# A change to a kernel

A Trainium2 kernel in raw Bass. Each change is traced through the code before it is run; then its result is given, and at the end why.

## The inputs

From the reference program:

~~~python
kernel_name = 'mk_seq_postln_d1_jaxref_r4_94e149'
~~~

The reference program's inputs, by name, type and shape:

~~~text
L0_attn_x: float32 [16, 1024, 256]
L0_attn_qW: float32 [4, 64, 64]
L0_attn_qb: float32 [4, 64]
L0_attn_kW: float32 [4, 64, 64]
L0_attn_kb: float32 [4, 64]
L0_attn_vW: float32 [4, 64, 64]
L0_attn_vb: float32 [4, 64]
L0_attn_oW: float32 [4, 64, 64]
L0_attn_ob: float32 [4, 64]
L0_attn_J: float32 [256]
L0_ffn_router_w: float32 [16, 256]
L0_ffn_correction_bias: float32 [16]
L0_ffn_gate_w: float32 [16, 256, 64]
L0_ffn_up_w: float32 [16, 256, 64]
L0_ffn_down_w: float32 [16, 64, 256]
L0_ffn_shared_gate_w: float32 [512, 256]
L0_ffn_shared_up_w: float32 [512, 256]
L0_ffn_shared_down_w: float32 [256, 512]
~~~

## The kernel

This version passes the check below. Parts that the changes do not touch are left out, as marked.

~~~python
from contextlib import ExitStack
import concourse.bass as bass
import numpy as np
from concourse import mybir
ALU = mybir.AluOpType
ACT = mybir.ActivationFunctionType
F32 = mybir.dt.float32
F16 = mybir.dt.float16
BF16 = mybir.dt.bfloat16
AX = mybir.AxisListType.X
P = 128
B, T, D = 16, 1024, 256
HEADS, DH, COMP = 16, 16, 64
NHG = 4
ST = T // P
QS = 256.0
SIGN = {(1, 0): -1.0, (2, 0): -1.0, (3, 0): -1.0, (2, 1): -1.0, (3, 2): -1.0, (1, 3): -1.0}
NTOK = B * T
TB = 512
NTB = NTOK // TB
SUB = TB // P
E, EH, HS = 16, 64, 512
# ... lines 23 to 25 left out
XS = 256.0
RSQRT = ("x", "half", "y0", "u1", "v1", "y1", "u2", "v2", "y2", "u3", "v3", "y3")
def rsqrt(dve, V, S, rnd, last, y, x, u, eps, scale):
    def step(ins):
        ins.then_inc(S.sem, 1)
    I32 = mybir.dt.int32
    S.wait(dve, rnd, last)
    step(V.tensor_scalar(u, x, eps, scale, ALU.add, ALU.mult))
    S.wait(dve, rnd, "x")
    step(V.tensor_scalar(y.bitcast(I32), u.bitcast(I32), 1, None, ALU.logical_shift_right))
    S.wait(dve, rnd, "half")
    step(V.tensor_scalar(y.bitcast(I32), y.bitcast(I32), -1.0, float(0x5f3759df), ALU.mult, ALU.add))
    for n in (1, 2, 3):
        S.wait(dve, rnd, f"y{n - 1}")
        step(V.tensor_tensor(x, y, y, ALU.mult))
        S.wait(dve, rnd, f"u{n}")
        step(V.scalar_tensor_tensor(out=x, in0=x, scalar=-0.5, in1=u, op0=ALU.mult, op1=ALU.mult))
        S.wait(dve, rnd, f"v{n}")
        step(V.scalar_tensor_tensor(out=y, in0=x, scalar=1.5, in1=y, op0=ALU.add, op1=ALU.mult))
class Steps:
    def __init__(self, sem, names):
        self.sem, self.at, self.n = sem, {s: i + 1 for i, s in enumerate(names)}, len(names)
    def wait(self, eng, rnd, step):
        eng.wait_ge(self.sem, rnd * self.n + self.at[step])
# ... lines 50 to 56 left out
def attention(nc, x, qW, qb, kW, kb, vW, vb, oW, ob, J, x1):
    xrows = x.rearrange("b t d -> (b t) d")
    with ExitStack() as ctx:
        def sb(name, shape, dt=F32):
            return ctx.enter_context(nc.sbuf_tensor(name, shape, dt))
        def sem(name):
            return ctx.enter_context(nc.semaphore(name))
        qk = sb("qk", [P, 2, 2, HEADS // 2, T], F16)
        vall = sb("v_all", [P, 2, ST, D])
        vstat = sb("v_stat", [P, ST, 4, 2, DH])
        prob = sb("prob", [P, 8, T])
        osb = sb("osb", [P, T])
        onorm = sb("o_norm", [P, T])
        rden = sb("rden", [P, 2, 16])
# ... lines 71 to 78 stand in the diff
        qkn = sb("qkn", [P, 2, 4, COMP])
        n2 = sb("n2", [P, 2, COMP])
# ... lines 81 to 87 stand in the diff
        bqkv = sb("bqkv", [P, 3, D])
        bo = sb("bo", [P, D])
        id32 = sb("id32", [P, P])
        jt = sb("jt", [P, 4])
        st6 = sb("st6", [P, ST, 6])
        mv = sb("mv", [P, ST, 2])
        rstd = sb("rstd", [P, ST])
        ru = sb("ru", [P, ST])
        spare = sb("spare", [P, 1])
        pspare = sb("pspare", [P, ST])
        base = prob[:, 0:3, :].rearrange("p a b -> p (a b)")
        wbase = base[:, 0:768].rearrange("p (m w o) -> p m w o", m=3, w=4)
        wobase = base[:, 768:1024].rearrange("p (w o) -> p w o", w=4)
        bbase = base[:, 1024:2048].rearrange("p (m w o) -> p m w o", m=4, w=4)
# ... lines 102 to 112 stand in the diff
        pool_setup = sem("pool_setup")
        dve_setup = sem("dve_setup")
        act_setup = sem("act_setup")
        w_max = sem("w_max")
        x_loaded = sem("x_loaded")
        y_loaded = sem("y_loaded")
        y_biased = sem("y_biased")
        x1_stored = sem("x1_stored")
        scores_done = sem("scores_done")
# ... lines 122 to 141 stand in the diff
        def each_iteration(eng, prologue, body, tail, batch_end=lambda b, par: None):
            def batch(b, par, edge):
                for hg in range(NHG):
                    body(b * 4 + hg, hg, b, par, edge)
                batch_end(b, par)
            prologue()
            batch(0, 0, "first")
# ... lines 149 to 151 left out
            batch(B - 3, 1, "")
            batch(B - 2, 0, "last but one")
            batch(B - 1, 1, "last")
            tail()
        def products(hg, b, edge):
            if edge == "first" and hg < 2:
                return None, None
# ... lines 159 to 167 stand in the diff
            def load_x(w):
                if not (isinstance(w, int) and w == 0):
                    PL_X.wait(sp, w - 1, "lo")
                sp.dma_start(xt[:], xrows[bass.ds(w * 2 * P, 2 * P), :].rearrange("(k p) d -> p k d", p=P)).then_inc(x_loaded, 16)
            def turn_x(w, k):
# ... lines 173 to 182 stand in the diff
                sp.dma_start_transpose(qk[:, par, :, :, s * P:s * P + P].rearrange("p m a t -> p (m a) t"),
                                       parts[:, k].rearrange("p m h s d -> p (m h s d)")).then_inc(turned[k], 16)
            def prologue():
                load_x(0)
                for m, v in enumerate((qb, kb, vb, ob)):
                    sp.dma_start(bbase[:, m], v.partition_broadcast(P)).then_inc(w_loaded, 16)
                for j in range(4):
                    for second in range(2):
                        r = 32 * j + DH * second
                        sp.dma_start(wobase[r:r + DH], oW[:, DH * j:DH * j + DH].rearrange("w d o -> d w o")).then_inc(wo_loaded, 16)
# ... lines 193 to 198 left out
            def body(g, hg, b, par, edge):
# ... lines 200 to 203 left out
                if hg == 0:
                    if edge != "first":
                        sp.wait_ge(x1_stored, b * 16)
                    sp.dma_start(ysb[:, par], token_tiles(xrows, b)).then_inc(y_loaded, 16)
# ... lines 208 to 212 left out
            def store(b, par):
                DV_LN.wait(sp, b, f"out{ST - 1}")
                sp.dma_start(token_tiles(x1, b), ysb[:, par]).then_inc(x1_stored, 16)
            def batch_end(b, par):
                if isinstance(b, int) and b == 0:
                    sp.sem_inc(x1_stored, 16)
                else:
                    store(b - 1, 1 - par)
            def tail():
                store(B - 1, 1)
                sp.wait_ge(x1_stored, 16 * (B + 1))
            each_iteration(sp, prologue, body, tail, batch_end)
        @block.gpsimd
        def _(pool):
            link, count = small_math(pool, nc, pool_setup)
            link(nc.gpsimd.memset(id32[:], 0.0))
            link(nc.gpsimd.affine_select(out=id32[:], in_=id32[:], compare_op=ALU.not_equal, fill=1.0, base=0,
# ... lines 230 to 243 stand in the diff
            split_x(1, 1)
            link(nc.gpsimd.memset(rows4[:], 1.0))
            link(nc.gpsimd.affine_select(out=rows4[:], in_=rows4[:], compare_op=ALU.is_ge, fill=0.0, base=0,
                                         pattern=[[-32, 4]], channel_multiplier=1))
            link(nc.gpsimd.affine_select(out=rows4[:], in_=rows4[:], compare_op=ALU.is_ge, fill=0.0, base=DH - 1,
                                         pattern=[[32, 4]], channel_multiplier=-1))
            link(nc.gpsimd.tensor_tensor(rows4[:, 0:2], rows4[:, 0:2], rows4[:, 2:4], ALU.add))
# ... lines 251 to 254 left out
            pool.wait_ge(w_loaded, 16 * NW)
            pool.wait_ge(wo_loaded, 16 * 8)
            for i in range(4):
                for o in range(4):
                    minus = (i, o) in SIGN
                    cols = slice(o * COMP, o * COMP + COMP)
# ... lines 261 to 264 left out
                    if i == 0:
                        nc.gpsimd.tensor_copy(bo[:, cols], src).then_inc(pool_setup, 1)
                    else:
                        nc.gpsimd.tensor_tensor(bo[:, cols], bo[:, cols], src, ALU.subtract if minus else ALU.add).then_inc(pool_setup, 1)
# ... lines 269 to 275 left out
            pool.wait_ge(dve_setup, DVE_SETUP)
            def stage_v(g, hg, par, s, first):
                if not first:
                    pool.wait_ge(pv_done, (g - 1) * 2 * ST + 2 * s + 2)
# ... lines 280 to 282 left out
            def body(g, hg, b, par, edge):
                if hg == 0:
                    DV_V.wait(pool, b * ST + ST - 1, "v")
# ... lines 286 to 289 left out
                if hg == 0:
                    pool.wait_ge(y_loaded, b * 16 + 16)
                    for s in range(ST):
                        nc.gpsimd.tensor_tensor(ysb[:, par, s], ysb[:, par, s], bo[:], ALU.add).then_inc(y_biased, 1)
            each_iteration(pool, lambda: None, body, lambda: None)
        @block.scalar
        def _(act):
            for m, w in enumerate((qW, kW, vW)):
                for half in range(2):
                    act.dma_start(wbase[64 * half:64 * half + 64, m], w.rearrange("w d o -> d w o")).then_inc(w_loaded, 16)
            act.wait_ge(dve_setup, J_REDUCED)
# ... lines 301 to 306 stand in the diff
                    if n % 2 == 0 and not (hg == 0 and edge == "first" and n < 8):
                        act.wait_ge(pv_done, g * 2 * ST + n // 2 - 3)
                    if hg == 0 and edge == "first" and n == 0:
                        act.wait_ge(pool_setup, POOL_SETUP)
                    nc.scalar.activation(prob[:, n % 8, :], psS[:, n % 2, :], ACT.Exp,
                                         scale=DH ** -0.5 / (QS * QS)).then_inc(exp_done, 1)
            each_iteration(act, lambda: None, body, lambda: None)
        @block.vector
        def _(dve):
# ... lines 316 to 325 left out
            def step(S, ins):
                ins.then_inc(S.sem, 1)
# ... lines 328 to 337 left out
            def unscale_of_x(w, k):
                DV_S.wait(dve, w, "pow")
                step(DV_S, V.tensor_scalar(xun[:, k], xpow[:, k], wun[:, 0:1], None, ALU.mult))
                step(DV_S, V.tensor_scalar(xunv[:, k], xpow[:, k], wunv[:, 0:1], None, ALU.mult))
            scale_of_x(0, 0)
            V.memset(vstat[:], 1.0).then_inc(dve_setup, 1)
            c[0] += 1
            dve.wait_ge(act_setup, 1)
            link(V.tensor_reduce(jt[:, 0:1], jk, AX, ALU.add))
# ... lines 347 to 357 stand in the diff
                    else:
# ... lines 359 to 368 stand in the diff
            link(V.tensor_scalar(ones, ones, ec, None, ALU.mult))
            dve.wait_ge(w_max, 2)
            link(V.tensor_scalar(wun[:], wall[:], 1e-15, 2.0 ** -10, ALU.max, ALU.mult))
            link(V.tensor_scalar(wun[:].bitcast(mybir.dt.int32), wun[:].bitcast(mybir.dt.int32), 0x7f800000, None, ALU.bitwise_and))
            link(V.reciprocal(wpow[:], wun[:]))
            link(V.tensor_scalar(hi, flat, wpow[:, 0:1], None, ALU.mult))
            link(V.scalar_tensor_tensor(out=lo, in0=flat, scalar=wpow[:, 0:1], in1=hi, op0=ALU.mult, op1=ALU.subtract))
            link(V.tensor_tensor(wunv[:], wun[:], ec, ALU.mult))
            assert c[0] == DVE_SETUP, c[0]
            dve.sem_inc(proj_added, 1)
            unscale_of_x(0, 0)
# ... lines 380 to 395 stand in the diff
                step(S, V.tensor_tensor(qkn[:], qkb[:], qkb[:], ALU.mult))
                S.wait(dve, u, "sq")
                step(S, V.tensor_tensor(qkn[:, :, 0:2], qkn[:, :, 0:2], qkn[:, :, 2:4], ALU.add))
                S.wait(dve, u, "n2a")
                step(S, V.tensor_tensor(n2[:], qkn[:, :, 0], qkn[:, :, 1], ALU.add))
            def inverse_norms(u):
                rsqrt(dve, V, S, u, "n2", rn[:], n2[:], nu[:], 1e-6, 1.0 / (QS * QS))
            def normalise(u, buf, free):
                S.wait(dve, u, RSQRT[-1])
                for_m = rn[:].unsqueeze(2).to_broadcast([P, 2, 4, COMP])
                step(S, V.tensor_tensor(qkn[:], qkb[:], for_m, ALU.mult))
                S.wait(dve, u, "norm")
                q, k = by_head(qkn, 0), by_head(qkn, 1)
                if free is not None:
                    dve.wait_ge(turned[buf], free)
                step(S, V.tensor_copy(parts[:, buf, 0, :, 0, :], q))
                step(S, V.tensor_copy(parts[:, buf, 1, :, 0, :], k))
            def low_parts(u, buf):
                q, k = by_head(qkn, 0), by_head(qkn, 1)
                S.wait(dve, u, "qhi")
                step(S, V.tensor_tensor(parts[:, buf, 0, :, 2, :], q, parts[:, buf, 0, :, 0, :], ALU.subtract))
                S.wait(dve, u, "khi")
                step(S, V.tensor_tensor(parts[:, buf, 1, :, 1, :], k, parts[:, buf, 1, :, 0, :], ALU.subtract))
                S.wait(dve, u, "qlo")
                step(S, V.tensor_copy(parts[:, buf, 0, :, 1:4:2, :], parts[:, buf, 0, :, 0:4:2, :]))
                S.wait(dve, u, "klo")
                step(S, V.tensor_copy(parts[:, buf, 1, :, 2:4, :], parts[:, buf, 1, :, 0:2, :]))
            def norm(g, second):
                N = DV_NORM
                def turn(h):
                    dve.wait_ge(pv_done, g * 2 * ST + 2 * ST - 1 + h)
# ... lines 427 to 429 left out
                def divide(h):
                    cols = slice(512 * h, 512 * h + 512)
                    turned = osb[:, cols].rearrange("p (b r) -> p b r", r=32)
                    mine = onorm[:, cols].rearrange("p (b r) -> p b r", r=32)[:, :, DH * second:DH * second + DH]
                    N.wait(dve, g, f"o{h}")
                    step(N, V.reciprocal(rden[:, h], turned[:, :, DH]))
                    N.wait(dve, g, f"r{h}")
                    step(N, V.tensor_tensor(mine, turned[:, :, 0:DH], rden[:, h].unsqueeze(2).to_broadcast([P, 16, DH]), ALU.mult))
                    if second:
# ... lines 439 to 449 stand in the diff
                    step(DV_LN, V.bn_stats(st6[:, s, :], ysb[:, par, s, :]))
            def ln_mean(n):
                DV_LN.wait(dve, n, f"stats{ST - 1}")
                V.memset(spare[:], 0.0)
                for s in range(ST):
# ... lines 455 to 457 left out
            def ln_out(n, par, tiles=range(ST)):
                DV_LN.wait(dve, n, RSQRT[-1])
                for s in tiles:
                    step(DV_LN, V.tensor_scalar(ysb[:, par, s, :], ysb[:, par, s, :], mv[:, s, 0:1], rstd[:, s:s + 1],
                                                ALU.subtract, ALU.mult))
            def prologue():
                for u in range(ST):
                    k, w = u % 2, u // 2
# ... lines 466 to 482 stand in the diff
                def scale_next():
                    if pairs_ahead(hg, edge):
                        scale_of_x(g + 5, 1 - hg % 2)
                        unscale_of_x(g + 5, 1 - hg % 2)
# ... lines 487 to 526 stand in the diff
                ln_stats(B - 1, 1)
                ln_mean(B - 1)
                ln_rstd(B - 1)
                ln_out(B - 1, 1)
# ... lines 531 to 558 stand in the diff
                n = 4 * s + j
                if not (first and n < 2):
                    pe.wait_ge(exp_done, g * 32 + n - 1)
                pair, h = hg * 2 + j % 2, j // 2
                for e in range(2):
                    r = slice(64 * e, 64 * e + 64)
                    mm = pe.matmul(psS[:, n % 2, 512 * e:512 * e + 512], qk[r, par, 1, pair, P * s:P * s + P],
                                   qk[r, par, 0, pair, 512 * h:512 * h + 512], start=True, stop=True, tile_position=(64 * e, 0))
                mm.then_inc(scores_done, 1)
            def pv(g, s, h):
# ... lines 569 to 571 left out
                if s == 0 and not (isinstance(g, int) and g == 0):
                    DV_NORM.wait(pe, g - 1, f"o{h}")
                for j in range(4):
                    mm = pe.matmul(psO[32 * j:32 * j + 32, h, :], vstat[:, s, j].rearrange("p a d -> p (a d)"),
                                   prob[:, (4 * s + 2 * h + j // 2) % 8, 512 * (j % 2):512 * (j % 2) + 512], start=(s == 0), stop=(s == ST - 1),
                                   tile_position=(0, 32 * j))
# ... lines 578 to 645 stand in the diff
                    for k in range(2):
                        pe.wait_ge(turned[k], 16 * (b * 4 + 4))
                for s in range(ST):
                    for j in range(4):
                        scores(g, hg, par, s, j, first)
                        if j == 1 and not (first and s == 0):
# ... lines 652 to 657 left out
                        if j in (0, 2):
                            filler(g, hg, b, edge, 2 * s + j // 2)
            def tail():
# ... lines 661 to 668 stand in the diff
POOL_IDS = 2
POOL_SETUP = POOL_IDS + 8 + 4 * 8 + 1
def feed_forward(nc, x1, rw, cb, gw, uw, dw, sgw, suw, sdw, out):
    with ExitStack() as ctx:
        def sb(name, shape, dt=F32):
            return ctx.enter_context(nc.sbuf_tensor(name, shape, dt))
        def ps(name, shape):
            return ctx.enter_context(nc.psum_tensor(name, shape, F32))
        def sem(name):
            return ctx.enter_context(nc.semaphore(name))
# ... lines 679 to 699 left out
        xT = sb("xTb", [P, 2, 2, TB])
# ... lines 701 to 732 left out
        pool_setup, pe_setup, dve_setup = sem("fpool_setup"), sem("fpe_setup"), sem("fdve_setup")
# ... lines 734 to 736 left out
        PE_F = Steps(sem("pe_front"), ["x0", "x1", "logits", "comb"])
        AC_F = Steps(sem("act_front"), ["x0", "h0", "x1", "h1", "sigmoid"])
        DV_X = Steps(sem("fdve_x"), ["l0", "l1"])
# ... lines 740 to 743 left out
        DV_F = Steps(sem("dve_front"), RSTEPS)
        PE_C = Steps(sem("pe_chunk"), [f"{n}{c}" for c in range(CH) for n in ("gate", "up", "comb")[:3 if c < CR else 2]])
# ... lines 746 to 748 left out
        DV_C = Steps(sem("dve_chunk"), [f"{n}{c}" for c in range(CH) for n in ("g", "u", "h")[:3 if c < CR else 2]])
        DV_L = Steps(sem("dve_lnb"), ["y"] + [f"s{i}" for i in range(SUB)] + [f"a{i}" for i in range(SUB)] + [*RSQRT]
# ... lines 751 to 754 left out
        def tiles(eng, prologue, main, tail):
# ... lines 756 to 762 left out
        def rows(a, i):
            return a[bass.ds(i * TB, TB), :].rearrange("(s p) d -> p s d", p=P)
        def step(S, ins):
            ins.then_inc(S.sem, 1)
# ... lines 767 to 769 left out
        def _(sp):
            def load(i, k):
                sp.dma_start(xb[:, k], rows(x1, i)).then_inc(x_loaded[k], 16)
            def prologue():
                load(0, 0)
                sp.dma_start(rl[0:E], rw).then_inc(shared_loaded, 16)
                sp.dma_start(cbias[:], cb.partition_broadcast(P)).then_inc(shared_loaded, 16)
                for half in range(2):
                    sp.dma_start(wg[:, half, 0:CR, :].rearrange("p c (e h) -> p (c e) h", e=2),
                                 gw[:, P * half:P * half + P, :].rearrange("e c h -> c e h")).then_inc(loads[0], 16)
                sp.dma_start(wd[:, 0:CR, :], dw.rearrange("(c e) h o -> (e h) c o", e=2)).then_inc(loads[2], 16)
                sp.sem_inc(stored, 16)
            def store(i):
                DV_L.wait(sp, i, f"n{SUB - 1}")
                sp.dma_start(rows(out, i), y[:]).then_inc(stored, 16)
            def main(i, k, edge):
                if edge != "last":
                    if edge != "first":
                        DV_L.wait(sp, i - 1, "y")
# ... lines 789 to 791 left out
            def tail():
                store(NTB - 1)
                sp.wait_ge(stored, 16 * (NTB + 1))
            tiles(sp, prologue, main, tail)
        @block.gpsimd
        def _(pool):
# ... lines 798 to 812 left out
            pool.wait_ge(dve_setup, MAXIMA)
            nc.gpsimd.partition_all_reduce(wall[:], wmax[:], P, bass.bass_isa.ReduceOp.max).then_inc(wmax_all, 1)
        @block.scalar
        def _(act):
            def front(i, k, what):
# ... lines 818 to 821 left out
                else:
                    PE_F.wait(act, i, "logits")
                    step(AC_F, nc.scalar.activation(sc[:].rearrange("p s e -> p (s e)"), psF[:, 0:SUB * E], ACT.Sigmoid,
                                                    scale=1.0 / XS))
# ... lines 826 to 830 left out
            def prologue():
                for src, dst in ((sgw, sgl), (suw, sul), (sdw, sdl)):
                    act.dma_start(dst[:], src.rearrange("(s p) d -> p s d", p=P)).then_inc(shared_loaded, 16)
                for half in range(2):
                    act.dma_start(wu[:, half, 0:CR, :].rearrange("p c (e h) -> p (c e) h", e=2),
                                  uw[:, P * half:P * half + P, :].rearrange("e c h -> c e h")).then_inc(loads[1], 16)
                for what in range(3):
                    front(0, 0, what)
                act.wait_ge(dve_setup, SCALES)
                for m in range(3):
                    nc.scalar.activation(wh[:, m, 0], wf[:, m], ACT.Identity, scale=wscale[:, m:m + 1]).then_inc(high_setup, 1)
            def main(i, k, edge):
                for c in range(CH):
# ... lines 844 to 848 left out
                    nc.scalar.activation(sig[:, c % 2, :], psG[:, c % 2, :], ACT.Sigmoid,
                                         scale=unscale[:, 0:1]).then_inc(sig_done, 1)
# ... lines 851 to 858 left out
        def _(dve):
            V = nc.vector
            banks = [psG[:, 0], psG[:, 1], psU[:, 0], psU[:, 1], psD[:, 0], psD[:, 1]]
            dsts = [wg[:, 0, CR:], wg[:, 1, CR:], wu[:, 0, CR:], wu[:, 1, CR:], wd[:, CR:, 0:P], wd[:, CR:, P:2 * P]]
            for n, (bank, dst) in enumerate(zip(banks, dsts)):
                dve.wait_ge(pe_setup, n + 2)
                V.tensor_copy(dst, bank.rearrange("p (s t) -> p s t", t=P)).then_inc(dve_setup, 1)
                if n == 0:
                    V.tensor_copy(wr[:], psC[:, 0:2 * E].rearrange("p (a e) -> p a e", a=2)).then_inc(dve_setup, 1)
            def find_maxima(*matrices):
                dve.wait_ge(dve_setup, NS)
                for m in matrices:
                    dve.wait_ge(loads[m], 16 * NLOADS[m])
                    V.tensor_reduce(wmax[:, m:m + 1], wf[:, m], AX, ALU.max, apply_absolute_value=True).then_inc(dve_setup, 1)
            def scale_weights():
                done = MAXIMA
                def link(ins):
                    nonlocal done
                    ins.then_inc(dve_setup, 1)
                    done += 1
                    dve.wait_ge(dve_setup, done)
# ... lines 880 to 890 left out
                for m in range(3):
                    dve.wait_ge(high_setup, m + 1)
                    V.scalar_tensor_tensor(out=wh[:, m, 1], in0=wf[:, m], scalar=wscale[:, m:m + 1], in1=wh[:, m, 0],
                                           op0=ALU.mult, op1=ALU.subtract).then_inc(dve_setup, 1)
# ... lines 895 to 898 left out
            def low(i, c):
                dve.wait_ge(high_done, i * CH + c + 1)
                V.tensor_tensor(hid16[:, c % 4, 1, :], hid[:, c % 2, :], hid16[:, c % 4, 0, :], ALU.subtract).then_inc(low_done, 1)
# ... lines 902 to 960 left out
            def combine(i, k):
# ... lines 962 to 966 left out
                DV_F.wait(dve, i, "r1")
# ... lines 968 to 1055 left out
        def _(pe):
            pe.wait_ge(pool_setup, FPOOL_SETUP)
            pe.wait_ge(shared_loaded, 16 * 5)
            for a in range(2):
                mm = pe.transpose(psC[:, E * a:E * a + E], rl[0:E, P * a:P * a + P], id32[0:E, 0:E])
            mm.then_inc(pe_setup, 1)
            for src, dst in ((sgl, psG), (sul, psU)):
                for a in range(2):
                    for s in range(CS):
                        mm = pe.transpose(dst[:, a, P * s:P * s + P], src[:, s, P * a:P * a + P], id32[:])
                    mm.then_inc(pe_setup, 1)
            for r in range(2):
                for s in range(CS):
                    mm = pe.transpose(psD[:, r, P * s:P * s + P], sdl[:, r, P * s:P * s + P], id32[:])
                mm.then_inc(pe_setup, 1)
            def front_x(i, k, a, load):
# ... lines 1072 to 1075 left out
                for s in range(SUB):
                    mm = pe.transpose(psF[:, P * s:P * s + P], xb[:, k, s, P * a:P * a + P], id32[:])
                step(PE_F, mm)
            def front_logits(i, k):
                AC_F.wait(pe, i, "h1")
                for s in range(SUB):
                    for a in range(2):
                        mm = pe.matmul(psF[:, E * s:E * s + E], xT[:, k, a, P * s:P * s + P], wr[:, a, :], start=(a == 0), stop=(a == 1))
                step(PE_F, mm)
            def front_comb(i, k):
                DV_F.wait(pe, i, "c3")
                for s in range(SUB):
                    mm = pe.transpose(psFh[:, P * s:P * s + P], comb[:, s, :], idb[:])
                step(PE_F, mm)
            def gate_up(i, k, c, edge):
                for w_, ps_, name in ((wg16, psG, "gate"), (wu16, psU, "up")):
# ... lines 1092 to 1096 left out
                    for a in range(2):
                        for wp, xp in ((0, 0), (0, 1), (1, 0)):
                            mm = pe.matmul(ps_[:, c % 2, :], w_[:, wp, a, c, :], xT16[:, k, xp, a, :],
# ... lines 1100 to 1109 left out
            def down(i, c, first_tile):
                pe.wait_ge(low_done, i * CH + c + 1)
                if c == 0 and first_tile:
                    pe.wait_ge(dve_setup, SCALES + 3)
                elif c == 0:
                    DV_L.wait(pe, i - 1, "y")
                for s in range(SUB):
                    for hp, wp in ((0, 0), (0, 1), (1, 0)):
                        mm = pe.matmul(psD[:, s // 2, D * (s % 2):D * (s % 2) + D], hid16[:, c % 4, hp, P * s:P * s + P],
# ... lines 1119 to 1153 left out
MAXIMA = 7 + 3
# ... lines 1155 to 1175 left out
~~~

## The check

Each version is built for the chip and then run in the instruction-level simulator with its race detector on. The run must end, and the outputs must be finite and agree with the reference within bounds. A version can fail by a data race, a semaphore race, a deadlock, NaN or inf, wrong values, a read of memory that it has not written, or a refusal by the build. The simulator fills memory that was never written with NaN and refuses most reads of bytes that still belong to an earlier tile. The race detector takes semaphore waits and drains, with what follows from them, as order. Queue order serves between TensorE's matmuls and transposes, except in the row-tile case below; on another engine it does not order a compute instruction's write after an earlier compute instruction's read, whatever the distance. It also counts as data races, when nothing orders them, two engines on one PSUM bank and 32-partition quadrant, reads included; two matmuls from different row tiles of one tiling mode into one bank and quadrant; and two Pool instructions in which different Q7 cores both read or both write the same 16 partitions, the cores being counted from each operand's start partition. A wait on an engine's compute instruction covers its earlier compute instructions. Most reads of SBUF or PSUM bytes last written under another tensor's name are refused, padding included.

## Change 1, to the kernel above

~~~diff
--- before.py
+++ after.py
@@ -71,8 +71,8 @@
         ot = sb("ot", [P, T])
         ysb = sb("y", [P, 2, ST, D])
         xt = sb("x_tile", [P, 2, D])
-        x16 = sb("x_parts", [P, 2, 2, D], F16)
-        xT = sb("xT", [P, 2, 2, 2, 2, P], F16)
+        x16 = sb("x_parts", [P, 2, 2, 4, 2, COMP], F16)
+        xT = sb("xT", [P, 2, 2, 2, 4, P], F16)
         xpow, xinv, xun, xunv = (sb(n, [P, 2, 2]) for n in ("x_pow", "x_inv", "x_un", "x_unv"))
         wpow, wall, wun, wunv = (sb(n, [P, 1]) for n in ("wq_pow", "wq_all", "wq_un", "wq_unv"))
         qkb = sb("qkb", [P, 2, 4, COMP])
@@ -81,7 +81,7 @@
         rn = sb("rn", [P, 2, COMP])
         nu = sb("nu", [P, 2, COMP])
         parts = sb("parts", [P, 2, 2, HEADS, 4, DH], F16)
-        wqkv = sb("wqkv", [P, 2, 2, 3, D], F16)
+        wqkv = sb("wqkv", [P, 2, 4, 2, D], F16)
         wo = sb("wo", [P, 2, D])
         half = sb("half", [P, 2, 2])
         rows4 = sb("rows4", [P, 4])
@@ -102,11 +102,10 @@
         jrow = base[:, 2048:2304]
         jk = base[:, 2304:2560]
         wtmp = base[:, 2560:3072].rearrange("p (m o) -> p m o", m=2)
-        wfull = prob[:, 3:5, :].rearrange("p a b -> p (a b)")[:, 0:1536].rearrange("p (a m o) -> p a m o", a=2, m=3)
+        wfull = prob[:, 3:5, :].rearrange("p a b -> p (a b)").rearrange("p (c m o) -> p c m o", c=4, m=2)
         psS = ctx.enter_context(nc.psum_tensor("psS", [P, 2, T], F32))
         psO = ctx.enter_context(nc.psum_tensor("psO", [P, 2, 512], F32))
-        pr0 = ctx.enter_context(nc.psum_tensor("pr0", [P, 512], F32))
-        pr1 = ctx.enter_context(nc.psum_tensor("pr1", [P, 512], F32))
+        pr = ctx.enter_context(nc.psum_tensor("pr", [P, 2, 512], F32))
         j_loaded = sem("j_loaded")
         w_loaded = sem("w_loaded")
         wo_loaded = sem("wo_loaded")
@@ -122,20 +121,21 @@
         exp_done = sem("exp_done")
         pv_done = sem("pv_done")
         v_staged = sem("v_staged")
+        proj_half = sem("proj_half")
         proj_done = sem("proj_done")
         proj_added = sem("proj_added")
         DV_S = Steps(sem("dve_scale"), ["max", "clamp", "pow", "inv", "un", "unv"])
-        PL_X = Steps(sem("pool_x"), ["hi", "xs", "lo"])
+        PL_X = Steps(sem("pool_x"), ["hi0", "hi1", "xs", "lo"])
         x_turned = sem("x_turned")
         turned = [sem(f"qk_turned{k}") for k in range(2)]
         sp_passed = sem("sp_passed")
-        PE_QK = Steps(sem("pe_qk"), ["q", "k"])
+        PE_QK = Steps(sem("pe_qk"), ["qk"])
         PE_V = Steps(sem("pe_v"), ["v"])
         DV_QKV = Steps(sem("dve_qkv"), ["qk", "sq", "n2a", "n2", *RSQRT, "norm", "qhi", "khi", "qlo", "klo", "qdup", "kdup"])
         DV_V = Steps(sem("dve_v"), ["v"])
         DV_LN = Steps(sem("dve_ln"), [f"stats{s}" for s in range(ST)] + [f"mean{s}" for s in range(ST)] + [*RSQRT]
                       + [f"out{s}" for s in range(ST)])
-        DV_NORM = Steps(sem("dve_norm"), ["o0", "o1", "r0", "m0", "r1", "m1"])
+        DV_NORM = Steps(sem("dve_norm"), ["o0", "r0", "m0", "o1", "r1", "m1"])
         DV_OT = Steps(sem("dve_ot"), ["n0", "n1"])
         NW = 6 + 4
         block = ctx.enter_context(nc.Block())
@@ -159,9 +159,10 @@
             return b * 2 + hg // 2 - 1, (0, 1) if hg % 2 == 0 else (2, 3)
         def pairs_ahead(hg, edge):
             return {"last": 0, "last but one": min(NHG - 1 - hg, 2)}.get(edge, 2)
-        OGROUPS = [(0, 0), (1, 2), (0, 4), (1, 6)]
+        OGROUPS = [0, 2, 4, 6]
         NOG = len(OGROUPS)
-        PIECES = ("q a", "k a", "q b", "k b", "out 0", "out 1", "v a", "v b")
+        PIECES = {0: "qk a", 1: "qk a", 3: "out 0", 4: "out 0", 6: "qk b", 7: "qk b", 9: "out 1", 10: "out 1", 12: "v", 13: "v"}
+        PART = {0: 0, 1: 1, 3: 0, 4: 1, 6: 0, 7: 1, 9: 0, 10: 1, 12: 0, 13: 1}
         @block.sync
         def _(sp):
             sp.dma_start(jrow, J.partition_broadcast(P)).then_inc(j_loaded, 16)
@@ -173,10 +174,10 @@
                 PL_X.wait(sp, w, "lo")
                 sp.sem_inc(sp_passed, 1)
                 if not (isinstance(w, int) and w < 2):
-                    PE_V.wait(sp, 2 * (w - 2) + 1, "v")
+                    PE_V.wait(sp, w - 2, "v")
                     sp.sem_inc(sp_passed, 1)
-                sp.dma_start_transpose(xT[:, k].rearrange("p k t a b -> p (k t a) b"),
-                                       x16[:].rearrange("p k t d -> p (k t d)")).then_inc(x_turned, 16)
+                sp.dma_start_transpose(xT[:, k].rearrange("p t k c b -> p (t k c) b"),
+                                       x16[:].rearrange("p t k c e r -> p (t k c e r)")).then_inc(x_turned, 16)
             def turn_qk(u, k, par, s):
                 DV_QKV.wait(sp, u, "kdup")
                 sp.sem_inc(sp_passed, 1)
@@ -230,14 +231,19 @@
                                          pattern=[[-1, P]], channel_multiplier=1))
             def split_x(w, k):
                 G, by = nc.gpsimd, xinv[:, k].unsqueeze(2).to_broadcast([P, 2, D])
+                twice = xt[:].rearrange("p k (c r) -> p (k c) r", r=COMP).unsqueeze(2).to_broadcast([P, 8, 2, COMP])
+                hi, lo = (x16[:, t].rearrange("p k c e r -> p (k c) e r") for t in range(2))
                 DV_S.wait(pool, w, "inv")
                 if not (isinstance(w, int) and w == 0):
                     pool.wait_ge(x_turned, 16 * w)
-                G.tensor_tensor(x16[:, :, 0], xt[:], by, ALU.mult).then_inc(PL_X.sem, 1)
-                PL_X.wait(pool, w, "hi")
+                for tile in range(2):
+                    of_tile = xinv[:, k, tile:tile + 1].unsqueeze(2).unsqueeze(3).to_broadcast([P, 4, 2, COMP])
+                    G.tensor_tensor(x16[:, 0, tile], xt[:, tile].rearrange("p (c r) -> p c r", r=COMP).unsqueeze(2).to_broadcast([P, 4, 2, COMP]),
+                                    of_tile, ALU.mult).then_inc(PL_X.sem, 1)
+                PL_X.wait(pool, w, "hi1")
                 G.tensor_tensor(xt[:], xt[:], by, ALU.mult).then_inc(PL_X.sem, 1)
                 PL_X.wait(pool, w, "xs")
-                G.tensor_tensor(x16[:, :, 1], xt[:], x16[:, :, 0], ALU.subtract).then_inc(PL_X.sem, 1)
+                G.tensor_tensor(lo, twice, hi, ALU.subtract).then_inc(PL_X.sem, 1)
             split_x(0, 0)
             pool.wait_ge(w_max, 1)
             nc.gpsimd.partition_all_reduce(wall[:], wpow[:], P, bass.bass_isa.ReduceOp.max).then_inc(w_max, 1)
@@ -301,6 +307,11 @@
             nc.scalar.activation(jk, jrow, ACT.Sin).then_inc(act_setup, 1)
             act.wait_ge(dve_setup, J_SUMMED)
             nc.scalar.activation(jt[:, 1:2], jt[:, 0:1], ACT.Exp, scale=0.1 / D).then_inc(act_setup, 1)
+            act.wait_ge(w_loaded, 16 * NW)
+            for i in range(4):
+                for o in range(4):
+                    nc.scalar.activation(wfull[64:P, i, :, o * COMP:o * COMP + COMP], wbase[64:P, 1:3, o ^ i, :], ACT.Copy,
+                                         scale=SIGN.get((i, o), 1.0)).then_inc(act_setup, 1)
             def body(g, hg, b, par, edge):
                 for n in range(4 * ST):
                     act.wait_ge(scores_done, g * 32 + n + 1)
@@ -347,11 +358,10 @@
             assert c[0] == J_SUMMED
             dve.wait_ge(w_loaded, 16 * NW)
             for i in range(4):
-                rows = slice(64 * (i % 2), 64 * (i % 2) + 64)
                 for o in range(4):
                     sgn = SIGN.get((i, o), 1.0)
                     cols = slice(o * COMP, o * COMP + COMP)
-                    V.tensor_scalar(wfull[rows, i // 2, :, cols], wbase[rows, :, o ^ i, :], sgn, None, ALU.mult).then_inc(dve_setup, 1)
+                    V.tensor_scalar(wfull[0:64, i, :, cols], wbase[0:64, 0:3:2, o ^ i, :], sgn, None, ALU.mult).then_inc(dve_setup, 1)
                     src = bbase[:, 0:3, o ^ i, :]
                     if i == 0:
                         V.tensor_copy(bqkv[:, :, cols], src).then_inc(dve_setup, 1)
@@ -359,10 +369,10 @@
                         V.tensor_tensor(bqkv[:, :, cols], bqkv[:, :, cols], src, ALU.add if sgn > 0 else ALU.subtract).then_inc(dve_setup, 1)
                 c[0] += 8
                 dve.wait_ge(dve_setup, c[0])
-            dve.wait_ge(act_setup, 2)
+            dve.wait_ge(act_setup, 2 + 16)
             ec = jt[:, 1:2]
-            flat = wfull.rearrange("p a m o -> p (a m o)")
-            hi, lo = (wqkv[:, t].rearrange("p a m o -> p (a m o)") for t in range(2))
+            flat = wfull.rearrange("p c m o -> p (c m o)")
+            hi, lo = (wqkv[:, t].rearrange("p c m o -> p (c m o)") for t in range(2))
             V.tensor_reduce(wpow[:], flat, AX, ALU.max, apply_absolute_value=True).then_inc(w_max, 1)
             link(V.tensor_scalar(bqkv[:, 2], bqkv[:, 2], ec, None, ALU.mult))
             ones = vstat[:, :, :, 1, :].rearrange("p s j d -> p (s j) d")
@@ -380,16 +390,16 @@
             S = DV_QKV
             def by_head(a, m):
                 return a[:, m].rearrange("p c (j d) -> p (c j) d", j=4)
-            def take_qk(u, k, pair, qk=pr1):
-                PE_QK.wait(dve, u, "k")
-                step(S, V.scalar_tensor_tensor(out=qkb[:].rearrange("p m c o -> p (m c o)"), in0=qk[:, 0:512],
-                                               scalar=xun[:, pair, k:k + 1], in1=bqkv[:, 0:2].rearrange("p m o -> p (m o)"),
+            def take_qk(u, k, pair, banks=pr[:]):
+                PE_QK.wait(dve, u, "qk")
+                step(S, V.scalar_tensor_tensor(out=qkb[:].rearrange("p m c o -> p m (c o)"), in0=banks[:, :, 0:D],
+                                               scalar=xun[:, pair, k:k + 1], in1=bqkv[:, 0:2],
                                                op0=ALU.mult, op1=ALU.add))
-            def take_v(u, k, pair, par, s, staged, v=None):
-                PE_V.wait(dve, u + (v is None and k == 0), "v")
+            def take_v(w, k, pair, par, s, staged):
+                PE_V.wait(dve, w, "v")
                 if staged is not None:
                     dve.wait_ge(v_staged, staged)
-                step(DV_V, V.scalar_tensor_tensor(out=vall[:, par, s, :], in0=pr0[:, D * k:D * k + D] if v is None else v[:, 0:D], scalar=xunv[:, pair, k:k + 1],
+                step(DV_V, V.scalar_tensor_tensor(out=vall[:, par, s, :], in0=pr[:, k, 0:D], scalar=xunv[:, pair, k:k + 1],
                                                in1=bqkv[:, 2], op0=ALU.mult, op1=ALU.add))
             def squares(u):
                 S.wait(dve, u, "qk")
@@ -439,11 +449,11 @@
                         N.wait(dve, g, f"m{h}")
                         step(DV_OT, V.transpose(ot[:, cols], onorm[:, cols]))
                 return turn, divide
-            def add_proj(pr, par, i):
-                bank, t = OGROUPS[i]
-                dve.wait_ge(proj_done, pr * NOG + i + 1)
-                dst = ysb[:, par, t:t + 2].rearrange("p s d -> p (s d)")
-                V.tensor_tensor(dst, dst, (pr1 if bank else pr0)[:], ALU.add).then_inc(proj_added, 1)
+            def add_proj(n, par, i):
+                t = OGROUPS[i]
+                dve.wait_ge(proj_done, n * NOG + i + 1)
+                dst = ysb[:, par, t:t + 2]
+                V.tensor_tensor(dst, dst, pr[:, :, 0:D], ALU.add).then_inc(proj_added, 1)
             def ln_stats(n, par):
                 dve.wait_ge(proj_added, (n + 1) * 2 * NOG + 1)
                 for s in range(ST):
@@ -466,17 +476,19 @@
                     if k == 0:
                         scale_of_x(w + 1, (w + 1) % 2)
                         unscale_of_x(w + 1, (w + 1) % 2)
-                    take_qk(u, k, w % 2, psS[:, 0, 512 * k:])
+                    take_qk(u, k, w % 2, psS[:, k].rearrange("p (m c) -> p m c", m=2))
                     squares(u)
                     inverse_norms(u)
-                    take_v(u, k, w % 2, 0, u, None, psS[:, 1, 512 * k:])
+                    if k:
+                        for tile in range(2):
+                            take_v(w, tile, w % 2, 0, 2 * w + tile, None)
                     normalise(u, k, 16 * (u // 2) if u > 1 else None)
                     low_parts(u, k)
             def body(g, hg, b, par, edge):
                 nxt, prep = 1 - par, edge != "last"
                 ua, ub = (g + 4) * 2, (g + 4) * 2 + 1
                 norm_group = not (edge == "first" and hg == 0)
-                pr, two = products(hg, b, edge)
+                n, two = products(hg, b, edge)
                 po = 1 - par if hg < 2 else par
                 norm_1, norm_2 = (edge != "first" and hg == h for h in (2, 3))
                 staged = None if edge == "first" else b * NHG * ST
@@ -487,40 +499,39 @@
                 if norm_group:
                     turn, divide = norm(g - 1, hg % 2 == 0)
                     turn(0)
+                    divide(0)
                     turn(1)
-                    divide(0)
-                scale_next()
-                if norm_group:
-                    divide(1)
+                for k, u in enumerate((ua, ub)):
+                    if prep:
+                        take_qk(u, k, hg % 2)
+                        squares(u)
+                        inverse_norms(u)
+                        normalise(u, k, 16 * (g + 4))
+                    if two:
+                        if hg == 2 and k == 0:
+                            dve.wait_ge(y_biased, b * ST + ST)
+                        add_proj(n, po, two[k])
+                    if prep:
+                        low_parts(u, k)
+                    if k == 0:
+                        scale_next()
+                        if norm_group:
+                            divide(1)
                 if norm_1:
                     ln_stats(b - 1, 1 - par)
                 if norm_2:
                     ln_rstd(b - 1)
                 if prep:
-                    for k, u in enumerate((ua, ub)):
-                        take_qk(u, k, hg % 2)
-                        squares(u)
-                        inverse_norms(u)
-                        normalise(u, k, 16 * (g + 4))
-                        low_parts(u, k)
-                if two:
-                    if hg == 2:
-                        dve.wait_ge(y_biased, b * ST + ST)
-                    add_proj(pr, po, two[0])
-                    add_proj(pr, po, two[1])
+                    for k in range(2):
+                        take_v(g + 4, k, hg % 2, nxt, hg * 2 + k, staged)
                 if norm_1:
                     ln_mean(b - 1)
-                if prep:
-                    take_v(ua, 0, hg % 2, nxt, hg * 2, staged)
                 if norm_2:
                     ln_out(b - 1, 1 - par)
-                if prep:
-                    take_v(ub, 1, hg % 2, nxt, hg * 2 + 1, staged)
             def tail():
                 turn, divide = norm(4 * B - 1, True)
                 for h in range(2):
                     turn(h)
-                for h in range(2):
                     divide(h)
                 for i in range(NOG):
                     add_proj(2 * B - 1, 1, i)
@@ -531,28 +542,26 @@
             each_iteration(dve, prologue, body, tail)
         @block.tensor
         def _(pe):
-            def project(m, k, buf, out_, parts_of_c=range(2)):
-                for a in parts_of_c:
+            def project(slot, tiles, buf, banks, done, part=None):
+                for c in range(4) if part is None else (2 * part, 2 * part + 1):
                     for xp, wp in ((0, 0), (1, 0), (0, 1)):
-                        mm = pe.matmul(out_, xT[:, buf, k, xp, a, :], wqkv[:, wp, a, m, :], start=(a == 0 and xp == wp),
-                                       stop=(a == 1 and wp == 1), skip_group_check=True)
-                return mm
-            def project_qk(m, k, buf, half):
-                mm = project(m, k, buf, pr1[:, D * m:D * m + D], half)
-                if 1 in half:
-                    mm.then_inc(PE_QK.sem, 1)
-            def project_v(k, buf, half):
-                mm = project(2, k, buf, pr0[:, D * k:D * k + D], half)
-                if 1 in half:
-                    mm.then_inc(PE_V.sem, 1)
-            def out_proj(pr, hp, i, half=range(2)):
-                bank, t0 = OGROUPS[i]
-                DV_OT.wait(pe, pr, "n0" if t0 < 4 else "n1")
-                for t in half:
-                    mm = pe.matmul((pr1 if bank else pr0)[:, D * t:D * t + D], ot[:, P * (t0 + t):P * (t0 + t) + P],
-                                   wo[:, hp, :], start=True, stop=True, skip_group_check=True)
-                if 1 in half:
-                    mm.then_inc(proj_done, 1)
+                        for e in range(2):
+                            r = slice(64 * e, 64 * e + 64)
+                            mm = pe.matmul(banks[:, e, 0:D], xT[r, buf, xp, tiles[e], c, :], wqkv[r, wp, c, slot, :],
+                                           start=(c == 0 and xp == wp), stop=(c == 3 and wp == 1), tile_position=(64 * e, 0),
+                                           skip_group_check=True)
+                if part != 0:
+                    mm.then_inc(done, 1)
+            def out_proj(n, hp, i, part):
+                t0 = OGROUPS[i]
+                DV_OT.wait(pe, n, "n0" if t0 < 4 else "n1")
+                if part:
+                    pe.wait_ge(proj_half, n * NOG + i + 1)
+                for e in range(2):
+                    t, r = e ^ part, slice(64 * e, 64 * e + 64)
+                    mm = pe.matmul(pr[:, t, 0:D], ot[r, P * (t0 + t):P * (t0 + t) + P], wo[r, hp, :], start=(part == 0),
+                                   stop=(part == 1), tile_position=(64 * e, 0), skip_group_check=True)
+                mm.then_inc(proj_done if part else proj_half, 1)
             def added(pr, i):
                 pe.wait_ge(proj_added, pr * NOG + i + 2)
             def scores(g, hg, par, s, j, first):
@@ -578,68 +587,53 @@
                 mm.then_inc(pv_done, 1)
             def prologue():
                 pe.wait_ge(dve_setup, DVE_SETUP)
-                for u in range(ST):
-                    w, k = u // 2, u % 2
-                    if k == 0:
-                        pe.wait_ge(x_turned, 16 * (w + 1))
-                    if u >= 2:
-                        DV_QKV.wait(pe, u - 2, "qk")
-                    for m in range(2):
-                        project(m, k, w % 2, psS[:, 0, 512 * k + D * m:512 * k + D * m + D]).then_inc(PE_QK.sem, 1)
-                    if u >= 2:
-                        DV_V.wait(pe, u - 2, "v")
-                    project(2, k, w % 2, psS[:, 1, 512 * k:512 * k + D]).then_inc(PE_V.sem, 1)
+                for w in range(ST // 2):
+                    pe.wait_ge(x_turned, 16 * (w + 1))
+                    for k in range(2):
+                        if w:
+                            DV_QKV.wait(pe, 2 * w - 2 + k, "qk")
+                        project(0, (k, k), w % 2, psS[:, k].rearrange("p (m c) -> p m c", m=2), PE_QK.sem)
+                    if w:
+                        DV_V.wait(pe, 2 * w - 1, "v")
+                    project(1, (0, 1), w % 2, pr[:], PE_V.sem)
                 for k in range(2):
-                    DV_V.wait(pe, ST - 2 + k, "v")
+                    DV_QKV.wait(pe, ST - 2 + k, "qk")
                 pe.wait_ge(pool_setup, POOL_SETUP)
             def filler(g, hg, b, edge, slot):
+                if slot not in PIECES:
+                    return
                 prep = edge != "last"
-                pr, two = products(hg, b, edge)
+                n, two = products(hg, b, edge)
                 hp = (hg // 2 - 1) % 2
                 ua, ub = (g + 4) * 2, (g + 4) * 2 + 1
-                buf = hg % 2
-                piece, half = PIECES[slot // 2], range(2) if slot % 2 else ()
-                if not half:
-                    return
-                opens = 0 in half
-                if prep and piece == "q a":
+                piece, part = PIECES[slot], PART.get(slot)
+                opens = part != 1
+                if prep and piece == "qk a":
                     if opens:
                         pe.wait_ge(x_turned, 16 * (g + 5))
-                        if hg == 0 and edge != "first":
-                            added(2 * b - 2, 3)
-                        elif hg == 3 or hg and edge != "first":
-                            added(b * 2 + (hg - 1) // 2 - 1, 1 if hg % 2 else 3)
-                        elif hg:
-                            DV_QKV.wait(pe, ua - 1, "qk")
-                    project_qk(0, 0, buf, half)
-                if prep and piece == "k a":
-                    project_qk(1, 0, buf, half)
-                if prep and piece == "q b":
-                    if opens:
+                        DV_V.wait(pe, ua - 1, "v")
+                    project(0, (0, 0), hg % 2, pr[:], PE_QK.sem, part)
+                if prep and piece == "qk b":
+                    if opens and two:
+                        added(n, two[0])
+                    elif opens:
                         DV_QKV.wait(pe, ua, "qk")
-                    project_qk(0, 1, buf, half)
-                if prep and piece == "k b":
-                    project_qk(1, 1, buf, half)
-                if two and piece == "out 0":
-                    if opens and (prep or hg == 0):
-                        DV_V.wait(pe, ua - 1, "v")
+                    project(0, (1, 1), hg % 2, pr[:], PE_QK.sem, part)
+                if prep and piece == "v":
+                    if opens and two:
+                        added(n, two[1])
                     elif opens:
-                        added(pr, two[0] - 2)
-                    out_proj(pr, hp, two[0], half)
-                if two and piece == "out 1":
-                    if opens and prep:
                         DV_QKV.wait(pe, ub, "qk")
-                    elif opens:
-                        added(pr, two[1] - 2)
-                    out_proj(pr, hp, two[1], half)
-                if prep and piece == "v a":
-                    if opens and two:
-                        added(pr, two[0])
-                    elif opens and hg:
-                        DV_V.wait(pe, ua - 1, "v")
-                    project_v(0, buf, half)
-                if prep and piece == "v b":
-                    project_v(1, buf, half)
+                    project(1, (0, 1), hg % 2, pr[:], PE_V.sem, part)
+                for k in range(2):
+                    if two and piece == f"out {k}":
+                        if opens and prep:
+                            DV_QKV.wait(pe, ub if k else ua, "qk")
+                        elif opens and hg == 0 and k == 0:
+                            DV_V.wait(pe, ua - 1, "v")
+                        elif opens:
+                            added(n, two[k] - 1)
+                        out_proj(n, hp, two[k], part)
             def body(g, hg, b, par, edge):
                 first = hg == 0 and edge == "first"
                 if hg == 0:
@@ -661,8 +655,9 @@
                 g = 4 * B - 1
                 pv(g, ST - 1, 1)
                 for i in range(NOG):
-                    added(2 * B - 1, i - 2)
-                    out_proj(2 * B - 1, 1, i)
+                    added(2 * B - 1, i - 1)
+                    for part in range(2):
+                        out_proj(2 * B - 1, 1, i, part)
             each_iteration(pe, prologue, body, tail)
 J_REDUCED, J_SUMMED = 5, 7
 DVE_SETUP = J_SUMMED + 4 * 8 + 8
~~~

### Trace

Step 1. Hunks in order.
- x16 grows to [P,2,2,4,2,64], xT to [P,2,2,2,4,P] and wqkv to [P,2,4,2,D].
- wfull becomes four components by two slots over all 2048 columns of prob[3:5]. pr0 and pr1 become one two-bank tensor pr.
- proj_half is added. PL_X has four steps, PE_QK one per u, PE_V one per pair w, and DV_NORM is reordered.
- OGROUPS, PIECES and PART are rewritten.
- SP: turn_x waits on PE_V w-2, and the transpose has new axes.
- Pool: split_x uses two hi instructions and duplicated operands.
- ACT: 16 Copy activations fill wfull rows 64..127.
- DVE: wfull rows 0..63, the act_setup wait, take_qk, take_v, add_proj, and the order of the prologue, body and tail.
- PE: project, out_proj, prologue, filler and tail.

Step 2. Space. x16 gains 2 KiB, xT 4 KiB and wqkv 2 KiB. The main tensors are qk 64, prob 32, vall 16, ysb 16, parts 8, xT 8, wqkv 8, x16 4 and roughly 30 of the rest. That makes about 187 KiB of the roughly 208 usable. PSUM is psS 4 banks, psO 2 and pr 2, which is 8 as before.

Step 3. Weight setup. Do both halves of wfull get written before the maximum?
- DVE writes rows 0..63 from `wbase[0:64, 0:3:2, ...]` (q, v). ACT writes rows 64..127 from `wbase[64:P, 1:3, ...]` (k, v). All shapes are [64,2,64].
- Both wait for w_loaded 16*NW. act_setup reaches 1 (Sin), 2 (Exp), then 18, and `dve.wait_ge(act_setup, 2 + 16)` matches.
- The DVE increments stay 8 per i, so DVE_SETUP holds.
- Does the later Exp into prob overrun ACT's own wbase reads? Exp waits on scores_done, PE on DVE_SETUP, and DVE on act_setup 18. Ordered.

Step 4. split_x. hi for one tile is [P,4,2,64] on all three operands; lo is [P,8,2,64] on all three, so three free dimensions each. xt is overwritten after "hi1", which covers hi0 too. lo waits "xs". Four increments match the four names. x16 is rewritten only after x_turned 16*w. All Pool operands start at partition 0, so no core crosses into another's partitions.

Step 5. Transpose. The source is 16 blocks of 128 columns in order (t k c), each e then r. The destination is (t k c) by 128. After it, rows 0..63 and 64..127 both hold component c. project reads `xT[r, buf, xp, tiles[e], c, :]` and `wqkv[r, wp, c, slot, :]`. Slot 0 gives q in bank 0 and k in bank 1; slot 1 gives v of tile 0 and of tile 1. Start holds only at c=0 with (0,0), stop at c=3 with wp=1. Row tile e always writes bank e, so the two row tiles never share a bank here.
For xT reuse, PE_V of w-2 is the last PE read of that buffer, after its qk matmuls, and matmuls complete in order.

Step 6. Prologue. For w=0, k=0 fills psS[:,0], k=1 fills psS[:,1], and v fills pr. For w=1 PE waits qk of u=0, then of u=1, then DV_V of u=1. For w=3 it waits u=4, u=5 and DV_V 5. DVE takes v(w) at odd u, two steps per w, so DV_V still counts tiles. At the end PE waits qk of u=6 and 7 before scores use psS; pr is protected by `DV_V.wait(pe, ua - 1, "v")`, which is 7 at g=0. Could xunv be rewritten under take_v? unscale writes the other pair; when it returns to the same pair it first waits for "pow", issued after take_v.

Step 7. pr in a middle body with products (b=2, hg=2: n=4, two=(0,1)).
- Slots 0,1: qk a after DV_V ua-1. Slots 3,4: out 0 after qk of ua. Slots 6,7: qk b after proj_added 4*4+0+2=18; add_proj i=0 brings it to 1+16+1=18.
- Slots 9,10: out 1 after qk of ub. Slots 12,13: v after proj_added 19. The next qk a waits the last DV_V.
- Without products, qk b and v wait ua and ub.
- Last batch: hg=0 out 0 waits DV_V 127, the final tile. hg=2 waits added(n,-1), all of the previous product.
- Tail: added(31,-1), then 0, 1, 2. All consistent.

Step 8. out_proj changes row tile on one bank: part 0 writes bank e from row tile e, part 1 writes bank 1-e. Is queue order all that stands between them? No: `pe.wait_ge(proj_half, n * NOG + i + 1)` waits for part 0's last matmul, which covers both. For n=0,i=0 the value is 1; for n=31,i=3 it is 128. Start clears in part 0, and part 1 accumulates onto set bits, so each bank sums both 64-row halves.

Step 9. DVE order. DV_NORM issues o0,r0,m0,o1,r1,m1, as the new list says, also in the tail.
- turn(1) overwrites osb columns last read by the previous m1; divide(0)'s wait for the new o0 covers m1. The lines inside turn are left out.
- ot is rewritten at hg even only after the previous body's add_proj waited for proj_done of i=3.
- qkn: squares(ub) waits for ub's "qk", issued after low_parts(ua), so the low-part reads are over. qkb is rewritten after the "norm" wait. parts waits on turned.
- ysb's second addition comes after many own-engine waits; at hg=2 y_biased precedes the first addition. ln_stats at hg=2 needs 8b+1, reached at hg=1.

Step 10. Deadlock. scale_next now stands behind add_proj(two[0]), hence behind PE slot 4. DVE's turn(0) and turn(1) need only the last pv of g-1. out 0 needs n0, which divide(0) issues before add_proj. divide(1) issues n1 for the next body. No printed cycle appears. If Pool did split_x(g+5) before staging V of g, then PE's pv, slot 4, DVE and Pool would form one; Pool's lines 286 to 289, which set that order, are left out, so this stays an open risk rather than a finding.

Step 11. Operands. take_qk reads [P,2,256] from two PSUM banks and bias [P,2,256] from SBUF, so one PSUM input. add_proj likewise. ACT reads and writes the same start partition. fp32 matmuls on 64-row tiles in out_proj are new here; the Trainium skill ties tiles to start partitions 0/32/64/96, which these satisfy, and states no dtype bar.

Step 12. No fault is established. The riskiest new access is out_proj's second part, which writes a bank that the other row tile has just written; the proj_half wait closes it. What remains is Pool's unseen order against the later scale_next. The forecast is a pass.

Verdict before the run: it passes the check (chance of passing: 77 in 100).

### Result

The version passed the check. It also gave the right result on a Trainium2 chip.

## Why change 1 passed

A near version failed with a data race:

~~~text
PsumBankConflict: PSUM bank conflict (core 0): PE WRITE(pr) and the earlier PE WRITE(pr) both use PSUM bank 7, partitions 0-31, and nothing orders them: the earlier instruction is PE instruction #736 and engine PE is only synchronized with PE instructions through #734. PSUM collision: two Tensor Engine matmuls from different row tiles (stationary operands at SBUF partitions 64 and 0, tiling mode 64x128) write the same PSUM bank quadrant (partitions 0-127 and 0-127) without ordering. The PE array runs different row tiles of one tiling mode concurrently; on trn2 this is NRT error 1004 (PSUM_COLLISION) at 4 or more fp32 columns per matmul and silently wrong sums at 1-2 columns.
[cut]
~~~

From that version to this one:

~~~diff
--- before.py
+++ after.py
@@ -122,4 +122,5 @@
         pv_done = sem("pv_done")
         v_staged = sem("v_staged")
+        proj_half = sem("proj_half")
         proj_done = sem("proj_done")
         proj_added = sem("proj_added")
@@ -555,10 +556,11 @@
                 t0 = OGROUPS[i]
                 DV_OT.wait(pe, n, "n0" if t0 < 4 else "n1")
+                if part:
+                    pe.wait_ge(proj_half, n * NOG + i + 1)
                 for e in range(2):
                     t, r = e ^ part, slice(64 * e, 64 * e + 64)
                     mm = pe.matmul(pr[:, t, 0:D], ot[r, P * (t0 + t):P * (t0 + t) + P], wo[r, hp, :], start=(part == 0),
                                    stop=(part == 1), tile_position=(64 * e, 0), skip_group_check=True)
-                if part:
-                    mm.then_inc(proj_done, 1)
+                mm.then_inc(proj_done if part else proj_half, 1)
             def added(pr, i):
                 pe.wait_ge(proj_added, pr * NOG + i + 2)
~~~

The easiest place to break was the rewritten `out_proj`. `pr` occupies PSUM banks 6 and 7. Part 0 sends row tile e to bank e. Part 1 uses `t, r = e ^ part, ...`, so each bank is then written from the other row tile.

In bank 7 the writers are part 0's e=1 matmul, at SBUF partition 64, and part 1's e=0 matmul, at partition 0. These match the message's "partitions 64 and 0", so they are likely the pair it reports.

TensorE queue order does not separate row tiles. The stated check excepts them, and the PSUM page says different row tiles may not access one bank at the same time. The near version had only that queue order between the parts.

This version increments `proj_half` on part 0's last matmul, and part 1 waits for `n * NOG + i + 1`. That is 1 for the first group and 128 for the last. By the check's rule, a wait on the last matmul covers the earlier one, so both banks are ordered. Part 1 then accumulates on part 0's sums.

`project` needs no such wait within a piece, because row tile e stays in bank e. Other reuse of `pr` is held by DVE waits such as `added(n, two[0])`. This version ran correctly on a chip. The near version on a chip is not run.

The trace in hindsight. Step 8 decided it: it asked whether only queue order stood between the parts and closed that with the `proj_half` wait, which is the line the near version lacks. Step 10's open doubt, Pool's order of `split_x` against V staging, rested on left-out lines; the completed run settles that no deadlock arises there. Step 9 also noted that the lines inside `turn` are left out. Step 11's doubt about fp32 matmuls on 64-row tiles is settled by the build and by the correct chip result.

To carry over. When a matmul's contraction is split over row tiles of one tiling mode that add into one PSUM bank and quadrant, check for a wait or an explicit drain between the writes of different row tiles, since TensorE queue order does not order them.
